# A change to a kernel

A Trainium2 kernel in raw Bass. Each change is traced through the code before it is run; then its result is given, and at the end why.

## The inputs

The reference program's inputs, by name, type and shape:

~~~text
x: float32 [4, 1024, 256]
ctx_1024: float32 [4, 64, 256]
L0_attn_W_qkv: float32 [256, 768]
L0_attn_b_qkv: float32 [768]
L0_attn_W_out: float32 [256, 256]
L0_attn_b_out: float32 [256]
L0_xattn_Wq: float32 [256, 256]
L0_xattn_bq: float32 [256]
L0_xattn_Wk: float32 [256, 256]
L0_xattn_bk: float32 [256]
L0_xattn_Wv: float32 [256, 256]
L0_xattn_bv: float32 [256]
L0_xattn_Wo: float32 [256, 256]
L0_xattn_bo: float32 [256]
L0_ffn_W_fc: float32 [1024, 256]
L0_ffn_ln_w: float32 [1024]
L0_ffn_ln_b: float32 [1024]
L0_ffn_W_proj: float32 [256, 1024]
~~~

## The kernel

This version passes the check below. Parts that the changes do not touch are left out, as marked.

~~~python
from contextlib import ExitStack
import concourse.bass as bass
from concourse import mybir
F32 = mybir.dt.float32
BF16 = mybir.dt.bfloat16
F32R = mybir.dt.float32r
ALU = mybir.AluOpType
ACT = mybir.ActivationFunctionType
AX = mybir.AxisListType
P = 128
B, S, E = 4, 1024, 256
H, D = 16, 16
CTX = 64
F = 1024
T = B * S
CH = 512
NCH = T // CH
BLK = CH // P
KT = E // P
HG = 4
NG = H // HG
GROUPS = B * NG
KB = S // P
QC = S // CH
MSLOTS = 66
UNITS = QC * KB
MAXT = UNITS * 4
PARTS = 2
SLOTS_Q = (0, 0, 1)
SLOTS_K = (0, 1, 0)
STRIPS = 2
# ... lines 32 to 38 stand in the diff
ABS_EPS = 1e-6
RING_PHASE = (("s", 2, 0), ("q2", 1, 0), ("s", 3, 0), ("s", 4, 0), ("s", 5, 0), ("s", 6, 0), ("out", 0, 1), ("out", 1, 1),
# ... lines 41 to 43 left out
PHASES = range(-2, NCH + 2)
# ... lines 45 to 62 stand in the diff
    x_v = x.rearrange("(c b p) e -> c p b e", b=BLK, p=P)
    out_v = out.rearrange("(c b p) e -> c p b e", b=BLK, p=P)
    ctx = ExitStack()
    with ctx:
        def sb(name, shape, dt=F32, where=ctx):
            return where.enter_context(nc.sbuf_tensor(name, shape, dt))
        def sem(name):
            return ctx.enter_context(nc.semaphore(name))
        ps = ctx.enter_context(nc.psum_tensor("ps", [P, 8, 512], F32))
        ident = sb("ident", [P, P])
        head_mask = sb("head_mask", [P, 8])
        half_mask = sb("half_mask", [P, 2])
# ... lines 75 to 78 left out
        b_out = sb("b_out", [P, E])
        b_q2 = sb("b_q2", [P, 2])
        b_k2 = sb("b_k2", [P, 2])
        b_v2 = sb("b_v2", [P, E])
        b_o2 = sb("b_o2", [P, E])
        ln_w = sb("ln_w", [P, HT])
        ln_b = sb("ln_b", [P, HT])
# ... lines 86 to 125 stand in the diff
        mt = sb("mt", [PARTS * 16, P], F32, ab)
        ab.close()
        on_raw = sb("on_raw", [P, KT, CH])
        r_raw = sb("r_raw", [P, KT, CH])
        onT = sb("onT", [P, KT, CH])
        x_in = sb("x_in", [P, BLK, E])
# ... lines 132 to 134 left out
        x2 = sb("x2", [P, BLK, E])
        x2_f = sb("x2_f", [P, 2, BLK, E])
        xn_1 = sb("xn_1", [P, BLK, E])
        xn_2 = sb("xn_2", [P, BLK, E])
        xn2T = sb("xn2T", [P, KT, CH])
        xn3T = sb("xn3T", [P, 2, KT, CH])
        q2T = sb("q2T", [P, KT, CH])
        nmx = sb("nmx", [P, 2 * BLK, 8])
        pe_ = sb("pe_", [P, 2 * BLK, CH])
        pT = sb("pT", [P, 2, 4, CH])
        psum = sb("psum", [P, 2 * BLK, 8])
        rsum = sb("rsum", [P, 2 * BLK, 8])
        o2T = sb("o2T", [P, KT, CH])
        gl = sb("gl", [P, 2, F])
        fstats = sb("fstats", [P, 2, 2, 6])
        fmv = sb("fmv", [P, 2, 2])
        fveps = sb("fveps", [P, 2])
        frstd = sb("frstd", [P, 2])
        xhat = sb("xhat", [P, BLK, F])
        fT = sb("fT", [P, 2, 2, CH])
# ... lines 155 to 160 stand in the diff
        x_loaded = sem("x_loaded")
        stats_done = sem("stats_done")
        mv_ready = sem("mv_ready")
        veps_done = sem("veps_done")
        rstd_ready = sem("rstd_ready")
        xn_ready = sem("xn_ready")
        tr_done = sem("tr_done")
# ... lines 168 to 174 stand in the diff
        parts_written = sem("parts_written")
# ... lines 176 to 182 stand in the diff
        m_split = sem("m_split")
        m_transposed = sem("m_transposed")
        m_copied = sem("m_copied")
        m_loaded = sem("m_loaded")
        st_done = sem("st_done")
        exp_done = sem("exp_done")
        pv_done = sem("pv_done")
        o_copied = sem("o_copied")
        o_written = sem("o_written")
# ... lines 192 to 245 left out
        def load_group(queue, b, g, loaded):
            for slots, base, dst in ((SLOTS_Q, 0, Qs[g]), (SLOTS_K, E, Ks[g])):
                for i, part in enumerate(slots):
                    rows = qk_scratch[part, base + g * HG * D:base + (g + 1) * HG * D, bass.ts(b, S)]
                    heads = rows.rearrange("(j r d) t -> r d j t", r=STRIPS, d=D)
# ... lines 251 to 287 stand in the diff
                    row = (j % STRIPS) * STRIP + STACK
                    sp.dma_start(Qs[g][row:row + PARTS, j // STRIPS, qc * CH:(qc + 1) * CH], mt[8 * j:8 * (j + 1), :]).then_inc(m_loaded, 16)
            def sums(scratch, b):
                return scratch[b].rearrange("h c (s q) -> (h c s) q", q=SQ)
            def r_write(b):
                sp.dma_start(sums(r_scratch, b), s_c[:, b, :]).then_inc(r_written, 16)
            def load_o(b, qc):
                sp.dma_start(on_raw[:], o_scratch[b * QC + qc].rearrange("(k p) t -> p k t", p=P)).then_inc(on_loaded, 16)
# ... lines 296 to 307 left out
            def phase_b(b, last):
                for g in range(NG):
                    G = b * NG + g
                    if last and g == 0:
                        sp.wait_ge(o_written, O_WRITES * 2 * NG * (B - 1))
                        for i in range(B - 1):
                            sp.dma_start(s_c[:, i, :], sums(s_scratch, i)).then_inc(s_loaded, 16)
                    m_rows(2 * G + 1, g, 1)
                    if last and g == NG - 1:
                        sp.wait_ge(recip_done, 1)
                        for i in range(B - 1):
                            r_write(i)
                        sp.wait_ge(r_written, 16 * (B - 1))
                        load_o(0, 0)
                        load_xc(0)
                    o_write(G, b, g, 0)
                    if not (last and g == NG - 1):
                        m_rows(2 * G + 2, (g + 1) % NG, 0)
# ... lines 326 to 332 stand in the diff
                sp.dma_start(out_v[c], xo[:]).then_inc(out_written, 16)
            for c in range(NCH):
                if c >= 4:
                    write_out(c - 4)
                if c == 2:
                    sp.wait_ge(recip_done, 2)
                    r_write(B - 1)
                    sp.wait_ge(r_written, 16 * B)
                if c + 1 < NCH:
                    sp.wait_ge(o_normed, c + 1)
                    load_o((c + 1) // QC, (c + 1) % QC)
                    sp.wait_ge(xb_ready, c + 1)
                    load_xc(c + 1)
            for c in range(NCH - 4, NCH):
                write_out(c)
# ... lines 348 to 354 stand in the diff
            pool.memset(msp[:], 0.0).then_inc(const_set, 1)
            pool.wait_ge(const_set, 4)
            def make_rstd(n, par=0):
                pool.wait_ge(mv_ready, n + 1)
# ... lines 359 to 390 stand in the diff
                pool.wait_ge(on_loaded, 16 * (1 + KT) * (c + 1))
                if c:
                    pool.wait_ge(out_done, 2 * c)
                pool.tensor_tensor(onT[:], on_raw[:], r_raw[:], ALU.mult).then_inc(o_normed, 1)
# ... lines 395 to 449 left out
            for c in PHASES:
# ... lines 451 to 464 left out
                    rstd_f(c - 1, blk)
# ... lines 466 to 481 stand in the diff
                    act.wait_ge(tr_done, 2 * c + k + 1)
                    act.activation(xnT_a[:, par, k, :], ps[:, k, :], ACT.Copy).then_inc(xT_copied, 1)
            def part1(c, m):
                act.wait_ge(qk_mm_done, 4 * c + m + 1)
                if m == 0:
# ... lines 487 to 515 stand in the diff
                    act.activation(prob[:, par, h].rearrange("p a q -> p (a q)"),
# ... lines 517 to 544 stand in the diff
                act.wait_ge(t2_done, 2 * c + k + 1)
                if c:
                    act.wait_ge(q2_done, 2 * c)
                act.activation(xn2T[:, k, :], ps[:, BANK["t2", c, k], :], ACT.Copy).then_inc(t2_copied, 1)
            def q2_copy(c, m):
# ... lines 550 to 554 left out
                act.activation(q2T[:, m, :], ps[:, BANK["q2", c, m], :], ACT.Identity,
                               scale=float(D) ** -0.5, bias=b_q2[:, m:m + 1]).then_inc(q2_copied, 1)
# ... lines 557 to 610 left out
            for c in PHASES:
# ... lines 612 to 645 left out
                o2_copy(c, 1)
# ... lines 647 to 654 stand in the diff
                dve.wait_ge(stats_done, n + 1)
                dve.tensor_copy(touch[:], stats[:, par, 0, 0:1])
                for blk in range(BLK):
                    i = dve.bn_aggr(mv[:, par, blk, :], stats[:, par, blk, :])
                i.then_inc(mv_ready, 1)
            def ln_apply(n, src, dst, par=0):
                dve.wait_ge(rstd_ready, n + 1)
                for blk in range(BLK):
                    i = dve.tensor_scalar(dst[:, blk, :], src[:, blk, :], mv[:, par, blk, 0:1], rstd[:, par, blk:blk + 1],
                                          ALU.subtract, ALU.mult)
# ... lines 665 to 701 stand in the diff
                reduce_early(3)
                for m in range(4):
                    rest1(c, m)
                    reduce_early(4 + m)
# ... lines 706 to 747 stand in the diff
            reciprocals(0, 0, B - 1)
            dve.wait_ge(c_weights, C_LOADS)
            n = 0
            dve.wait_ge(prep_mm, 1)
            for m in range(KT):
                src = ps[:, 5, m * B * CTX:(m + 1) * B * CTX].rearrange("p (b t) -> p b t", b=B)
# ... lines 754 to 756 left out
            i.then_inc(prep_done, 1)
# ... lines 758 to 760 left out
            for b in range(B):
# ... lines 762 to 769 left out
                i.then_inc(prep_done, 1)
                n += 1
                dve.wait_ge(prep_done, n)
            dve.wait_ge(prep_mm, 4)
            dve.tensor_scalar(thr[:, 0, :], ps[:, 5, 0:2], 1.0 / (E * F), ABS_EPS, ALU.mult, ALU.add).then_inc(prep_done, 1)
            n += 1
            dve.wait_ge(prep_done, n)
            dve.tensor_scalar(thr[:, 1, :], thr[:, 0, :], 0.5, None, ALU.mult)
# ... lines 778 to 787 stand in the diff
                                         scalar=thr[:, 1, i:i + 1], in1=neg,
# ... lines 789 to 796 stand in the diff
            def add_b_f():
                dve.wait_ge(prep_mm, 5)
                dve.tensor_copy(b_f[:], ps[:, 6, 0:E]).then_inc(prep_done, 1)
# ... lines 800 to 982 left out
        def _(pe):
            def mm(o, lhsT, rhs, k, n, **kw):
                return pe.matmul(o, lhsT, rhs, start=(k == 0), stop=(k == n - 1), **kw)
# ... lines 986 to 1002 left out
            def a_qk(c, m, par, first):
                if not first:
                    pe.wait_ge(parts_ready, 4 * c + m - 3)
                for k in range(KT):
                    i = mm(ps[:, 4 + m, :], w_qkv[:, k, m * P:(m + 1) * P], xnT_a[:, par, k, :], k, KT)
                i.then_inc(qk_mm_done, 1)
# ... lines 1009 to 1055 stand in the diff
                                   w_k2[:, k, m * P:(m + 1) * P], ctx_dup[:, k, :, 0, :], k, KT)
                elif n <= 2:
                    for b in (2 * n - 2, 2 * n - 1):
                        for k in range(KT):
                            i = mm(ps[:, 5 + n, (b % 2) * E:(b % 2 + 1) * E],
# ... lines 1061 to 1165 stand in the diff
                if (kind, c, i) in BEFORE:
                    kind0, c0, i0 = BEFORE[kind, c, i]
                    reader, per_chunk = freed[kind0]
# ... lines 1169 to 1332 left out
    rows = np.arange(P)[:, None]
# ... lines 1334 to 1355 left out
~~~

## The check

Each version is built for the chip and then run in the instruction-level simulator with its race detector on. The run must end, and the outputs must be finite and agree with the reference within bounds. A version can fail by a data race, a semaphore race, a deadlock, NaN or inf, wrong values, a read of memory that it has not written, or a refusal by the build. The simulator fills memory that was never written with NaN and refuses most reads of bytes that still belong to an earlier tile.

## Change 1, to the kernel above

~~~diff
--- before.py
+++ after.py
@@ -32,7 +32,9 @@
 STRIP = P // STRIPS
 STACK = len(SLOTS_Q) * D
 ROWS = STACK + PARTS
-GROUP_LOADS = 16 * (2 * len(SLOTS_Q) * STRIPS + 1)
+GROUP_LOADS = 16 * 2 * len(SLOTS_Q) * STRIPS
+VCOL = D + 1
+V_ALL = T // P * H * VCOL
 HT = F // P
 PAIRS = H // 2
 LN_EPS = 1e-5
@@ -45,18 +47,34 @@
 RING = [(kind, c + off, i) for c in PHASES for kind, i, off in RING_PHASE if 0 <= c + off < NCH]
 BANK = {tile: n % 4 for n, tile in enumerate(RING)}
 BEFORE = {tile: RING[n - 4] for n, tile in enumerate(RING) if n >= 4}
-C_LOADS = 16 * (2 * KT + 7 + 9)
+C_LOADS = 16 * (2 * KT + 5 + 9)
+F_LOADS = 16 * 2
 O_WRITES = 16 * (HG + 1)
-EARLY = 4
+EARLY = 3
+EARLY_TILES = 8 * (NCH - EARLY)
+LEAD = 56
+LAST_ROWS = GROUPS * UNITS - 13
+TILES = GROUPS * MAXT
+HALF = MAXT // 2
+HALVES = 2 * GROUPS
 PREP_STEPS = 2 + 2 * B + 2 + 4 + 2
 SQ = QC * CH * H // P
-def max_slot(t):
-    return t + (t >= 8) + (t >= 40)
-M_SLOTS = (41, 8)
+def max_place(t):
+    group, i = divmod(t, MAXT)
+    qc, i = divmod(i, HALF)
+    pair, blk, half, strip = i // 16, i // 4 % 4, i // 2 % 2, i % 2
+    return group, qc, 2 * pair + strip, blk, half
+MAX_RING = []
+for t in range(EARLY_TILES, TILES):
+    if t % HALF == EARLY_TILES % HALF:
+        MAX_RING.append(("rows", t // HALF - 1))
+    MAX_RING.append(("tile", t))
+MAX_RING.append(("rows", HALVES - 1))
+MAX_BANK = {use: 5 + n % 3 for n, use in enumerate(MAX_RING)}
+MAX_BEFORE = {use: MAX_RING[n - 3] for n, use in enumerate(MAX_RING) if n >= 3}
 def build(nc, x, ctxT, wqkv, bqk, bv, wout, bout, wqT, bq2, wkT, bk2, wvT, bv2, woT, bo2,
           wfcT, lnw, lnb, wpT, ident_in, head_mask_in, half_mask_in, out):
     qk_scratch = nc.dram_tensor("qk_scratch", (PARTS, 2 * E, T), F32, kind="Internal").ap()
-    v_scratch = nc.dram_tensor("v_scratch", (B, NG, P, KB, P), F32, kind="Internal").ap()
     o_scratch = nc.dram_tensor("o_scratch", (NCH, E, CH), F32, kind="Internal").ap()
     s_scratch = nc.dram_tensor("s_scratch", (B, H, QC, CH), F32, kind="Internal").ap()
     r_scratch = nc.dram_tensor("r_scratch", (B, H, QC, CH), F32, kind="Internal").ap()
@@ -86,40 +104,39 @@
         w_out = sb("w_out", [P, KT, E])
         w_q2 = sb("w_q2", [P, KT, E])
         w_o2 = sb("w_o2", [P, KT, E])
-        t_fc = sb("t_fc", [P, KT, F])
-        t_p = sb("t_p", [P, HT, E])
+        lb = sb("lb", [P, HT, P])
         b_f = sb("b_f", [P, E])
         s_c = sb("s_c", [P, B, SQ])
         abs_sum = sb("abs_sum", [P, 2])
         thr = sb("thr", [P, 3, 2])
-        kbd = sb("kbd", [P, B, KT * 8 * CTX])
-        vbd = sb("vbd", [P, B, PAIRS, 2 * D])
         touch = sb("touch", [P, 1])
         eps = sb("eps", [P, 4])
         stats = sb("stats", [P, 2, BLK, 6])
         mv = sb("mv", [P, 2, BLK, 2])
         veps = sb("veps", [P, 2, BLK])
         rstd = sb("rstd", [P, 2, BLK])
+        with ExitStack() as a_only:
+            xa = sb("xa", [P, 2, BLK, E], F32, a_only)
+            xn_a = sb("xn_a", [P, BLK, E], F32, a_only)
+            xnT_a = sb("xnT_a", [P, 2, KT, CH], F32, a_only)
+            w_qkv = sb("w_qkv", [P, KT, 3 * E], F32, a_only)
+            parts = sb("parts", [P, 4, PARTS, CH], F32, a_only)
+        t_fc = sb("t_fc", [P, KT, F])
+        t_p = sb("t_p", [P, HT, E])
+        kbd = sb("kbd", [P, B, KT * 8 * CTX])
+        vbd = sb("vbd", [P, B, PAIRS, 2 * D])
         ab = ctx.enter_context(ExitStack())
-        xa = sb("xa", [P, BLK, E], F32, ab)
-        xn_a = sb("xn_a", [P, BLK, E], F32, ab)
-        xnT_a = sb("xnT_a", [P, 2, KT, CH], F32, ab)
-        w_qkv = sb("w_qkv", [P, KT, 3 * E], F32, ab)
+        ot = sb("ot", [P, CH], F32, ab)
+        prob = sb("prob", [P, 2, 2, 2, CH], F32, ab)
+        Qs = [sb(f"Qs{i}", [P, HG // STRIPS, S], F32, ab) for i in range(NG)]
+        Ks = [sb(f"Ks{i}", [P, HG // STRIPS, S], F32, ab) for i in range(NG)]
+        V_all = sb("V_all", [P, V_ALL + D], F32, ab)
         w_fc = sb("w_fc", [P, KT, F], F32, ab)
         w_p = sb("w_p", [P, HT, E], F32, ab)
         w_k2 = sb("w_k2", [P, KT, E], F32, ab)
         w_v2 = sb("w_v2", [P, KT, E], F32, ab)
         ctx_dup = sb("ctx_dup", [P, KT, B, 2, CTX], F32, ab)
         v2b = sb("v2b", [P, E], F32, ab)
-        vx = sb("vx", [P, BLK, H, 32], F32, ab)
-        Qs = [sb(f"Qs{i}", [P, HG // STRIPS, S], F32, ab) for i in range(NG)]
-        Ks = [sb(f"Ks{i}", [P, HG // STRIPS, S], F32, ab) for i in range(NG)]
-        Vs = [sb(f"Vs{i}", [P, KB, P], F32, ab) for i in range(NG)]
-        a_only = ab.enter_context(ExitStack())
-        parts = sb("parts", [P, 4, PARTS, CH], F32, a_only)
-        a_only.close()
-        prob = sb("prob", [P, 2, 2, 2, CH], F32, ab)
-        ot = sb("ot", [P, CH], F32, ab)
         maxes = sb("maxes", [P, 2, 16, 2], F32, ab)
         mrow = sb("mrow", [P, 16], F32, ab)
         msp = sb("msp", [P, P], F32, ab)
@@ -155,6 +172,7 @@
         xo = sb("xo", [P, BLK, E])
         a_weights = sem("a_weights")
         c_weights = sem("c_weights")
+        f_weights = sem("f_weights")
         const_set = sem("const_set")
         ones_set = sem("ones_set")
         abs_summed = sem("abs_summed")
@@ -168,7 +186,6 @@
         xT_copied = sem("xT_copied")
         v_mm_done = sem("v_mm_done")
         v_copied = sem("v_copied")
-        v_written = sem("v_written")
         qk_mm_done = sem("qk_mm_done")
         part1_done = sem("part1_done")
         parts_ready = sem("parts_ready")
@@ -176,7 +193,7 @@
         prep_mm = sem("prep_mm")
         prep_done = sem("prep_done")
         group_loaded = [sem(f"group_loaded{i}") for i in range(NG)]
-        first_loaded = [sem(f"first_loaded{i}") for i in range(NG - 1)]
+        first_loaded = [sem("first_loaded")]
         max_mm_done = sem("max_mm_done")
         max_reduced = sem("max_reduced")
         m_step = sem("m_step")
@@ -251,37 +268,23 @@
                     for r in range(STRIPS):
                         lo = r * STRIP + i * D
                         queue.dma_start(dst[lo:lo + D, :, :], heads[r]).then_inc(loaded[g], 16)
-            queue.dma_start(Vs[g][:], v_scratch[b, g]).then_inc(loaded[g], 16)
         @block.sync
         def _(sp):
             for n, (t, d) in enumerate(((ident, ident_in), (w_qkv, wqkv.rearrange("(k p) n -> p k n", p=P)),
                                         (b_qk, bqk), (b_v, bv.partition_broadcast(P)))):
                 sp.dma_start(t[:], d).then_inc(a_weights, 16)
-            def phase_a(c, last):
-                b, kb = c // 2, (c % 2) * BLK
-                sp.wait_ge(v_copied, 2 * c + 2)
-                for g in range(NG):
-                    sp.dma_start(v_scratch[b, g, :, bass.ds(kb, BLK), :],
-                                 vx[:, :, g * HG:(g + 1) * HG, :].rearrange("p b h d -> p b (h d)")
-                                 ).then_inc(v_written, 16)
+            def phase_a(c):
                 for m in range(4):
                     sp.wait_ge(parts_ready, 4 * c + m + 1)
                     sp.dma_start(qk_scratch[:, m * P:(m + 1) * P, bass.ts(c, CH)].rearrange("s p t -> p s t"),
                                  parts[:, m]).then_inc(parts_written, 16)
-            phase_a(0, False)
-            with sp.Fori(1, 3) as c:
-                phase_a(c, False)
+            phase_a(0)
+            phase_a(1)
             sp.wait_ge(const_set, 4 + NG)
-            for g in range(3):
-                c = 3 + g
-                sp.wait_ge(v_written, 16 * NG * c)
-                sp.wait_ge(parts_written, 16 * 4 * c)
-                load_group(sp, 0, g, first_loaded)
-                phase_a(c, False)
-            with sp.Fori(6, NCH) as c:
-                phase_a(c, False)
-            sp.wait_ge(v_written, 16 * NG * NCH)
-            sp.wait_ge(parts_written, 16 * 4 * NCH)
+            sp.wait_ge(parts_written, 16 * 4 * 2)
+            load_group(sp, 0, 0, first_loaded)
+            for c in range(2, NCH):
+                phase_a(c)
             def m_rows(f, g, qc):
                 sp.wait_ge(m_copied, f + 1)
                 for j in range(HG):
@@ -326,7 +329,7 @@
                     o_write(G, b, g, 1)
             for b in range(B):
                 phase_b(b, b == B - 1)
-            sp.wait_ge(o_written, O_WRITES * 2 * GROUPS)
+            sp.wait_ge(o_written, O_WRITES * HALVES)
             sp.dma_start(s_c[:, B - 1, :], sums(s_scratch, B - 1)).then_inc(s_loaded, 16)
             def write_out(c):
                 sp.wait_ge(out_added, 2 * c + 2)
@@ -348,7 +351,8 @@
             sp.wait_ge(out_written, 16 * NCH)
         @block.gpsimd
         def _(pool):
-            pool.dma_start(xa[:], x_v[0]).then_inc(x_loaded, 16)
+            pool.dma_start(xa[:, 0], x_v[0]).then_inc(x_loaded, 16)
+            pool.dma_start(xa[:, 1], x_v[1]).then_inc(x_loaded, 16)
             pool.memset(ones[:], 1.0).then_inc(const_set, 1)
             pool.memset(mhalf[:], -0.5).then_inc(const_set, 1)
             pool.memset(eps[:], LN_EPS).then_inc(const_set, 1)
@@ -359,32 +363,24 @@
                 pool.tensor_tensor(veps[:, par], mv[:, par, :, 1], eps[:], ALU.add).then_inc(veps_done, 1)
                 pool.wait_ge(veps_done, n + 1)
                 pool.tensor_tensor(rstd[:, par], veps[:, par], mhalf[:], ALU.pow).then_inc(rstd_ready, 1)
-            def phase_a(c):
-                make_rstd(c + 1)
-                pool.wait_ge(xn_ready, c + 2)
-                if not (isinstance(c, int) and c == NCH - 2):
-                    pool.dma_start(xa[:], x_v[c + 2]).then_inc(x_loaded, 16)
-            make_rstd(0)
-            pool.wait_ge(xn_ready, 1)
-            pool.dma_start(xa[:], x_v[1]).then_inc(x_loaded, 16)
             for g in range(NG):
                 pool.wait_ge(const_set, 4 + g)
                 pool.memset(Ks[g][:], 1.0).then_inc(const_set, 1)
             pool.wait_ge(const_set, 4 + NG)
-            phase_a(0)
-            with pool.Fori(1, NCH - 2) as c:
-                phase_a(c)
-            phase_a(NCH - 2)
-            pool.wait_ge(v_written, 16 * NG * NCH)
+            for c in range(NCH):
+                make_rstd(c)
+                if c + 2 < NCH:
+                    pool.wait_ge(xn_ready, c + 1)
+                    pool.dma_start(xa[:, c % 2], x_v[c + 2]).then_inc(x_loaded, 16)
+                if c == 5:
+                    pool.wait_ge(parts_written, 16 * 4 * 2)
+                    load_group(pool, 0, 1, group_loaded)
+            load_group(pool, 0, 2, group_loaded)
+            load_group(pool, 0, 3, group_loaded)
             pool.wait_ge(parts_written, 16 * 4 * NCH)
-            def phase_b(b, last):
-                for g in range(NG):
-                    if not last or g == 0:
-                        if b or g:
-                            pool.wait_ge(pv_done, UNITS * (b * NG + g))
-                        load_group(pool, b + (g + 3) // NG, (g + 3) % NG, group_loaded)
-            for b in range(B):
-                phase_b(b, b == B - 1)
+            for G in range(GROUPS - NG):
+                pool.wait_ge(pv_done, UNITS * (G + 1))
+                load_group(pool, G // NG + 1, G % NG, group_loaded)
             def normalise(c):
                 if not 0 <= c < NCH:
                     return
@@ -466,16 +462,6 @@
                 x_plus_b(c + 2)
         @block.scalar
         def _(act):
-            for h in range(2):
-                for k in range(KT):
-                    act.dma_start(ctx_dup[:, k, :, h, :],
-                                  ctxT[k * P:(k + 1) * P, :].rearrange("p (b t) -> p b t", b=B)).then_inc(c_weights, 16)
-            for t, d in ((w_out, wout), (w_q2, wqT), (w_k2, wkT), (w_v2, wvT), (w_o2, woT), (w_fc, wfcT), (w_p, wpT)):
-                act.dma_start(t[:], d.rearrange("(k p) n -> p k n", p=P)).then_inc(c_weights, 16)
-            for t, d in ((b_q2, bq2), (b_k2, bk2), (ln_w, lnw), (ln_b, lnb), (head_mask, head_mask_in),
-                         (half_mask, half_mask_in), (b_out, bout.partition_broadcast(P)),
-                         (b_v2, bv2.partition_broadcast(P)), (b_o2, bo2.partition_broadcast(P))):
-                act.dma_start(t[:], d).then_inc(c_weights, 16)
             act.wait_ge(a_weights, 16 * 4)
             def xT_copy(c, par):
                 for k in range(KT):
@@ -487,29 +473,40 @@
                     act.wait_ge(parts_written, 16 * 4 * c)
                 act.activation(parts[:, m, 0, :].bitcast(F32R), ps[:, 4 + m, :], ACT.Identity,
                                bias=b_qk[:, m:m + 1]).then_inc(part1_done, 1)
-            def phase_a(c, par, last=False):
+            def load_f_weights():
+                act.dma_start(w_fc[:], wfcT.rearrange("(k p) n -> p k n", p=P)).then_inc(f_weights, 16)
+                act.dma_start(w_p[:], wpT.rearrange("(k p) n -> p k n", p=P)).then_inc(f_weights, 16)
+            def load_c_weights():
+                for h in range(2):
+                    for k in range(KT):
+                        act.dma_start(ctx_dup[:, k, :, h, :],
+                                      ctxT[k * P:(k + 1) * P, :].rearrange("p (b t) -> p b t", b=B)).then_inc(c_weights, 16)
+                for t, d in ((w_out, wout), (w_q2, wqT), (w_k2, wkT), (w_v2, wvT), (w_o2, woT)):
+                    act.dma_start(t[:], d.rearrange("(k p) n -> p k n", p=P)).then_inc(c_weights, 16)
+                for t, d in ((b_q2, bq2), (b_k2, bk2), (ln_w, lnw), (ln_b, lnb), (head_mask, head_mask_in),
+                             (half_mask, half_mask_in), (b_out, bout.partition_broadcast(P)),
+                             (b_v2, bv2.partition_broadcast(P)), (b_o2, bo2.partition_broadcast(P))):
+                    act.dma_start(t[:], d).then_inc(c_weights, 16)
+            xT_copy(0, 0)
+            for c in range(NCH):
                 part1(c, 0)
-                if not last:
-                    xT_copy(c + 1, 1 - par)
+                if c + 1 < NCH:
+                    xT_copy(c + 1, (c + 1) % 2)
                 for m in range(1, 4):
                     part1(c, m)
-            xT_copy(0, 0)
-            phase_a(0, 0)
-            with act.Fori(1, NCH - 1, 2) as c:
-                phase_a(c, 1)
-                phase_a(c + 1, 0)
-            phase_a(NCH - 1, 1, True)
-            junk = vx[:].rearrange("p b h d -> p (b h d)")
-            act.wait_ge(v_written, 16 * NG * NCH)
-            act.wait_ge(c_weights, C_LOADS)
+                if c == 4:
+                    load_f_weights()
+            load_c_weights()
+            junk = prob[:, 1].rearrange("p h a q -> p (h a q)")
+            act.wait_ge(f_weights, F_LOADS)
             for i, w in enumerate((w_fc, w_p)):
                 act.wait_ge(abs_summed, i)
                 act.activation(junk, w[:].rearrange("p k n -> p (k n)"), ACT.Abs,
                                accum_out=abs_sum[:, i:i + 1]).then_inc(abs_summed, 1)
-            def m_copy(f, qc):
+            def m_copy(f):
                 act.wait_ge(m_transposed, f + 1)
                 act.wait_ge(m_loaded, 16 * HG * f)
-                act.activation(mt[:].bitcast(F32R), ps[0:PARTS * 16, 5 + M_SLOTS[qc] % 3, 0:P], ACT.Copy).then_inc(m_copied, 1)
+                act.activation(mt[:].bitcast(F32R), ps[0:PARTS * 16, MAX_BANK["rows", f], 0:P], ACT.Copy).then_inc(m_copied, 1)
             def exps(U, par):
                 for h in range(2):
                     act.wait_ge(st_done, 2 * U + h + 1)
@@ -517,28 +514,20 @@
                                    ps[:, 2 * h:2 * h + 2, :].rearrange("p a q -> p (a q)"),
                                    ACT.Exp).then_inc(exp_done, 1)
             act.wait_ge(abs_summed, 2)
-            m_copy(0, 0)
+            m_copy(0)
             exps(0, 0)
-            def phase_b(b, last):
-                for g in range(NG):
-                    G = b * NG + g
-                    end = last and g == NG - 1
-                    for s in range(UNITS):
-                        U = G * UNITS + s
-                        if s == 2:
-                            m_copy(2 * G + 1, 1)
-                        if s == 10 and not end:
-                            m_copy(2 * G + 2, 0)
-                        if not (end and s == UNITS - 1):
-                            act.wait_ge(pv_done, U)
-                            exps(U + 1, (s + 1) % 2)
-                        if s % KB == KB - 1:
-                            qc = s // KB
-                            act.wait_ge(pv_done, U + 1)
-                            act.wait_ge(o_written, O_WRITES * (2 * G + qc))
-                            act.activation(ot[:], ps[:, 4, :], ACT.Copy).then_inc(o_copied, 1)
-            for b in range(B):
-                phase_b(b, b == B - 1)
+            for U in range(GROUPS * UNITS):
+                if U % KB == 4 and U // KB + 1 < HALVES - 1:
+                    m_copy(U // KB + 1)
+                if U == LAST_ROWS:
+                    m_copy(HALVES - 1)
+                if U + 1 < GROUPS * UNITS:
+                    act.wait_ge(pv_done, U)
+                    exps(U + 1, (U + 1) % 2)
+                if U % KB == KB - 1:
+                    act.wait_ge(pv_done, U + 1)
+                    act.wait_ge(o_written, O_WRITES * (U // KB))
+                    act.activation(ot[:], ps[:, 4, :], ACT.Copy).then_inc(o_copied, 1)
             def t2_copy(c, k):
                 if not 0 <= c < NCH:
                     return
@@ -647,8 +636,11 @@
                 c_exp(c + 1, 0)
         @block.vector
         def _(dve):
-            dve.memset(vx[:, :, :, D:32], float(E) ** 0.5).then_inc(ones_set, 1)
-            def ln_stats(n, src, par=0):
+            values = V_all[:, 0:V_ALL].rearrange("p (b h d) -> p b h d", b=T // P, h=H)
+            dve.memset(values[:, :, :, D:VCOL], float(E) ** 0.5).then_inc(ones_set, 1)
+            dve.memset(V_all[:, V_ALL:], 0.0).then_inc(ones_set, 1)
+            def ln_stats(n, src):
+                par = 0
                 for blk in range(BLK):
                     i = dve.bn_stats(stats[:, par, blk, :], src[:, blk, :])
                 i.then_inc(stats_done, 1)
@@ -665,37 +657,52 @@
                 i.then_inc(xn_ready, 1)
             def a_stats(c):
                 dve.wait_ge(x_loaded, 16 * (c + 1))
-                ln_stats(c, xa)
+                ln_stats(c, xa[:, c % 2])
             def a_apply(c):
                 dve.wait_ge(tr_done, 2 * c)
-                ln_apply(c, xa, xn_a)
+                ln_apply(c, xa[:, c % 2], xn_a)
             def v_copy(c, i):
-                if i == 0:
-                    dve.wait_ge(v_written, 16 * NG * c)
                 dve.wait_ge(v_mm_done, 2 * c + i + 1)
-                dve.tensor_tensor(vx[:, 2 * i:2 * i + 2, :, 0:D],
+                dve.tensor_tensor(values[:, BLK * c + 2 * i:BLK * c + 2 * i + 2, :, 0:D],
                                   ps[:, 2, :].rearrange("p (b h d) -> p b h d", b=2, h=H),
                                   b_v[:].rearrange("p (b h d) -> p b h d", b=1, h=H).broadcast_to([P, 2, H, D]),
                                   ALU.add).then_inc(v_copied, 1)
-            def reduce_tile(G, t, early=False):
-                dve.wait_ge(max_mm_done, MAXT * G + t + 1)
-                qc, i = divmod(t, MAXT // 2)
-                dve.tensor_reduce(maxes[:, qc, i // 2, i % 2:i % 2 + 1], ps[:, 3 if early else 5 + max_slot(t) % 3, :], AX.X,
-                                  ALU.max).then_inc(max_reduced, 1)
+            def reduce_tile(t):
+                dve.wait_ge(max_mm_done, t + 1)
+                group, qc, j, blk, half = max_place(t)
+                dve.tensor_reduce(maxes[:, qc, j * BLK + blk, half:half + 1],
+                                  ps[:, 3 if t < EARLY_TILES else MAX_BANK["tile", t], :], AX.X, ALU.max).then_inc(max_reduced, 1)
+                if t >= HALF and t % HALF < 3:
+                    split_max(t // HALF - 1, t % HALF)
+            def split_max(f, step):
+                qc = f % 2
+                halves = msp[:, 0:PARTS * 16].rearrange("p (j s k) -> p j s k", j=HG, s=PARTS)
+                row = mrow[:].rearrange("p (j k) -> p j k", j=HG)
+                if step == 0:
+                    dve.wait_ge(max_reduced, HALF * (f + 1))
+                    dve.tensor_tensor(mrow[:], maxes[:, qc, :, 0], maxes[:, qc, :, 1], ALU.max).then_inc(m_step, 1)
+                elif step == 1:
+                    dve.wait_ge(m_step, 2 * f + 1)
+                    dve.wait_ge(m_transposed, f)
+                    dve.tensor_scalar(halves[:, :, 0, :].bitcast(F32R), row, -1.0, None, ALU.mult).then_inc(m_step, 1)
+                elif step == 2:
+                    dve.wait_ge(m_step, 2 * f + 2)
+                    dve.scalar_tensor_tensor(out=halves[:, :, 1, :].bitcast(F32R), in0=row, scalar=-1.0, in1=halves[:, :, 0, :],
+                                             op0=ALU.mult, op1=ALU.subtract).then_inc(m_split, 1)
             def rest1(c, m):
                 dve.wait_ge(part1_done, 4 * c + m + 1)
                 dve.scalar_tensor_tensor(out=parts[:, m, 1, :].bitcast(F32R), in0=ps[:, 4 + m, :], scalar=b_qk[:, m:m + 1],
                                          in1=parts[:, m, 0, :], op0=ALU.add, op1=ALU.subtract).then_inc(parts_ready, 1)
-            def phase_a(c, last=False, early=None):
+            def phase_a(c):
                 def reduce_early(k):
-                    if early is not None:
-                        reduce_tile(0, early + k, True)
-                if not last:
+                    if c >= EARLY:
+                        reduce_tile(8 * (c - EARLY) + k)
+                if c + 1 < NCH:
                     a_stats(c + 1)
                 reduce_early(0)
                 v_copy(c, 0)
                 reduce_early(1)
-                if not last:
+                if c + 1 < NCH:
                     a_apply(c + 1)
                 v_copy(c, 1)
                 reduce_early(2)
@@ -706,42 +713,13 @@
             a_stats(0)
             a_apply(0)
             dve.wait_ge(a_weights, 16 * 4)
-            dve.wait_ge(ones_set, 1)
-            phase_a(0)
-            with dve.Fori(1, EARLY) as c:
+            dve.wait_ge(ones_set, 2)
+            for c in range(NCH):
                 phase_a(c)
-            for c in range(EARLY, NCH):
-                phase_a(c, c == NCH - 1, 8 * (c - EARLY))
-            def split_max(f, qc, step):
-                halves = msp[:, 0:PARTS * 16].rearrange("p (j s k) -> p j s k", j=HG, s=PARTS)
-                row = mrow[:].rearrange("p (j k) -> p j k", j=HG)
-                if step == 0:
-                    dve.wait_ge(max_reduced, (MAXT // 2) * (f + 1))
-                    dve.tensor_tensor(mrow[:], maxes[:, qc, :, 0], maxes[:, qc, :, 1], ALU.max).then_inc(m_step, 1)
-                elif step == 1:
-                    dve.wait_ge(m_step, 2 * f + 1)
-                    dve.wait_ge(m_transposed, f)
-                    dve.tensor_scalar(halves[:, :, 0, :].bitcast(F32R), row, -1.0, None, ALU.mult).then_inc(m_step, 1)
-                elif step == 2:
-                    dve.wait_ge(m_step, 2 * f + 2)
-                    dve.scalar_tensor_tensor(out=halves[:, :, 1, :].bitcast(F32R), in0=row, scalar=-1.0, in1=halves[:, :, 0, :],
-                                             op0=ALU.mult, op1=ALU.subtract).then_inc(m_split, 1)
-            def max_pass(G, start=0):
-                for t in range(start, MAXT):
-                    reduce_tile(G, t)
-                    if t % (MAXT // 2) < 3:
-                        if t >= MAXT // 2:
-                            split_max(2 * G, 0, t - MAXT // 2)
-                        else:
-                            split_max(2 * G - 1, 1, t)
-            max_pass(0, MAXT // 2)
-            def phase_b(b, last):
-                for g in range(NG - 1 if last else NG):
-                    max_pass(b * NG + g + 1)
-            for b in range(B):
-                phase_b(b, b == B - 1)
+            for t in range(EARLY_TILES, TILES):
+                reduce_tile(t)
             for step in range(3):
-                split_max(2 * GROUPS - 1, 1, step)
+                split_max(HALVES - 1, step)
             def reciprocals(n, lo, hi):
                 dve.wait_ge(s_loaded, 16 * hi)
                 dve.reciprocal(s_c[:, lo:hi, :], s_c[:, lo:hi, :]).then_inc(recip_done, 1)
@@ -778,10 +756,11 @@
             dve.tensor_scalar(thr[:, 2, :], thr[:, 0, :], -0.5, None, ALU.mult).then_inc(prep_done, 1)
             n += 1
             dve.wait_ge(prep_done, n)
-            neg = vx[:].rearrange("p b h d -> p (b h d)")
+            dve.wait_ge(f_weights, F_LOADS)
+            neg = Ks[0][:].rearrange("p a t -> p (a t)")
             for i, (w, ternary) in enumerate(((w_fc, t_fc), (w_p, t_p))):
                 wf = w[:].rearrange("p k n -> p (k n)")
-                dve.tensor_scalar(neg, wf, thr[:, 2, i:i + 1], None, ALU.is_lt).then_inc(prep_done, 1)
+                dve.tensor_scalar(neg.bitcast(F32R), wf, thr[:, 2, i:i + 1], None, ALU.is_lt).then_inc(prep_done, 1)
                 n += 1
                 dve.wait_ge(prep_done, n)
                 dve.scalar_tensor_tensor(out=ternary[:].rearrange("p k n -> p (k n)").bitcast(F32R), in0=wf,
@@ -789,8 +768,7 @@
                                          op0=ALU.is_gt, op1=ALU.subtract).then_inc(prep_done, 1)
                 n += 1
                 dve.wait_ge(prep_done, n)
-            dve.tensor_tensor(vx[:, 0:2].rearrange("p b h d -> p (b h d)").rearrange("p (t c) -> p t c", t=HT),
-                              ln_b[:, :, None].broadcast_to([P, HT, P]),
+            dve.tensor_tensor(lb[:], ln_b[:, :, None].broadcast_to([P, HT, P]),
                               ones[:, None, :].broadcast_to([P, HT, P]), ALU.mult).then_inc(prep_done, 1)
             n += 1
             assert n == PREP_STEPS - 1
@@ -1009,47 +987,45 @@
             def stack(src, j, rows, cols):
                 lo = (j % STRIPS) * STRIP
                 return src[lo:lo + rows, j // STRIPS, cols].bitcast(F32R)
-            def early_tile(t):
-                j, blk, half = t // 8, (t % 8) // 2, t % 2
-                if t:
-                    pe.wait_ge(max_reduced, t)
-                pe.matmul(ps[:, 3, :], stack(Qs[0], j, STACK, slice(blk * P, (blk + 1) * P)),
-                          stack(Ks[0], j, STACK, slice(half * 512, (half + 1) * 512)),
+            def score_tile(bank, t):
+                group, qc, j, blk, half = max_place(t)
+                g, q0 = group % NG, qc * CH + blk * P
+                pe.matmul(ps[:, bank, :], stack(Qs[g], j, STACK, slice(q0, q0 + P)),
+                          stack(Ks[g], j, STACK, slice(half * 512, (half + 1) * 512)),
                           start=True, stop=True).then_inc(max_mm_done, 1)
-            def phase_a(c, par, last=False, early=None):
+            def phase_a(c):
                 def tile(k):
-                    if early is not None:
-                        early_tile(early + k)
-                first = isinstance(c, int) and c == 0
+                    if c >= EARLY:
+                        t = 8 * (c - EARLY) + k
+                        if t:
+                            pe.wait_ge(max_reduced, t)
+                        score_tile(3, t)
+                par = c % 2
+                if c == EARLY:
+                    pe.wait_ge(first_loaded[0], GROUP_LOADS)
                 tile(0)
                 a_v(c, par, 0)
                 tile(1)
-                a_qk(c, 0, par, first)
+                a_qk(c, 0, par, c == 0)
                 tile(2)
                 a_v(c, par, 1)
-                if not last:
+                if c + 1 < NCH:
                     a_transpose(c + 1)
                 for m in range(1, 4):
                     tile(2 + m)
-                    a_qk(c, m, par, first)
+                    a_qk(c, m, par, c == 0)
                 tile(6)
                 tile(7)
             pe.wait_ge(a_weights, 16 * 4)
             pe.wait_ge(const_set, 4)
             a_transpose(0)
-            phase_a(0, 0)
-            phase_a(1, 1)
-            with pe.Fori(2, EARLY, 2) as c:
-                phase_a(c, 0)
-                phase_a(c + 1, 1)
-            pe.wait_ge(first_loaded[0], GROUP_LOADS)
-            for c in range(EARLY, NCH):
-                phase_a(c, c % 2, c == NCH - 1, 8 * (c - EARLY))
+            for c in range(NCH):
+                phase_a(c)
             def prepare(n):
                 if n == 0:
                     pe.wait_ge(c_weights, C_LOADS)
-                    pe.wait_ge(max_reduced, MAXT * GROUPS)
-                    pe.wait_ge(m_copied, 2 * GROUPS)
+                    pe.wait_ge(max_reduced, TILES)
+                    pe.wait_ge(m_copied, HALVES)
                     for m in range(KT):
                         for k in range(KT):
                             i = mm(ps[:, 5, m * B * CTX:(m + 1) * B * CTX].rearrange("p (b t) -> p b t", b=B),
@@ -1061,105 +1037,77 @@
                                    ctx_dup[:, k, b, :, :].rearrange("p c t -> p (c t)"), w_v2[:, k, :], k, KT)
                 elif n == 4:
                     pe.wait_ge(prep_done, PREP_STEPS - 1)
-                    lb = vx[:, 0:2].rearrange("p b h d -> p (b h d)")
                     for t in range(HT):
-                        i = mm(ps[:, 6, 0:E], lb[:, t * P:(t + 1) * P], t_p[:, t, :], t, HT)
+                        i = mm(ps[:, 6, 0:E], lb[:, t, :], t_p[:, t, :], t, HT)
                 else:
                     pe.wait_ge(abs_summed, 2)
                     pe.wait_ge(prep_done, 1)
                     i = pe.matmul(ps[:, 5, 0:2], ones[:], abs_sum[:], start=True, stop=True)
                 i.then_inc(prep_mm, 1)
-            pe.wait_ge(parts_ready, 4 * NCH)
-            def slot_free(G, k, first):
-                k -= 3
-                if k in M_SLOTS:
-                    f = 2 * G + (0 if k == M_SLOTS[0] else -1)
-                    if not (first and k == M_SLOTS[1]):
-                        pe.wait_ge(m_copied, f + 1)
-                elif k >= 0:
-                    t = [max_slot(t) for t in range(MAXT)].index(k)
-                    pe.wait_ge(max_reduced, MAXT * G + t + 1)
-                elif not first:
-                    pe.wait_ge(max_reduced, MAXT * G + k + 1)
-            def max_tile(G, g, t, first=False):
-                qc, i = divmod(t, MAXT // 2)
-                j, blk, half = i // 8, (i % 8) // 2, i % 2
-                q0 = qc * CH + blk * P
-                slot_free(G, max_slot(t), first)
-                pe.matmul(ps[:, 5 + max_slot(t) % 3, :], stack(Qs[g], j, STACK, slice(q0, q0 + P)),
-                          stack(Ks[g], j, STACK, slice(half * 512, (half + 1) * 512)),
-                          start=True, stop=True).then_inc(max_mm_done, 1)
-            def max_transpose(G, f, qc, last=False):
-                k = M_SLOTS[qc]
-                if last:
-                    pe.wait_ge(max_reduced, MAXT * GROUPS)
-                else:
-                    slot_free(G, k, False)
+            def max_bank(kind, n):
+                if (kind, n) in MAX_BEFORE:
+                    kind0, n0 = MAX_BEFORE[kind, n]
+                    pe.wait_ge(max_reduced if kind0 == "tile" else m_copied, n0 + 1)
+                return MAX_BANK[kind, n]
+            def max_tile(t):
+                if t >= TILES:
+                    return
+                if t % HALF == EARLY_TILES % HALF:
+                    max_transpose(t // HALF - 1)
+                if t % MAXT == 0:
+                    b, g = divmod(t // MAXT, NG)
+                    pe.wait_ge(group_loaded[g], GROUP_LOADS * (b + (g > 0)))
+                score_tile(max_bank("tile", t), t)
+            def max_transpose(f):
+                r = max_bank("rows", f)
                 pe.wait_ge(m_split, f + 1)
-                pe.transpose(ps[:, 5 + k % 3, 0:P], msp[:], ident[:]).then_inc(m_transposed, 1)
-            def scores(U, g, s, h, free=True):
-                qc, kb = divmod(s, KB)
-                if free:
+                pe.transpose(ps[:, r, 0:P], msp[:], ident[:]).then_inc(m_transposed, 1)
+            def scores(U, h):
+                group, s = divmod(U, UNITS)
+                if group == NG * B:
+                    return
+                g, (qc, kb) = group % NG, divmod(s, KB)
+                if kb == 0 and h == 0:
+                    pe.wait_ge(m_loaded, 16 * HG * (U // KB + 1))
+                if U:
                     pe.wait_ge(exp_done, 2 * U + h - 1)
-                for j in (2 * h, 2 * h + 1):
+                for j in ((1, 0), (2, 3))[h]:
                     i = pe.matmul(ps[:, j, :], stack(Ks[g], j, ROWS, slice(kb * P, (kb + 1) * P)),
                                   stack(Qs[g], j, ROWS, slice(qc * CH, (qc + 1) * CH)), start=True, stop=True)
                 i.then_inc(st_done, 1)
-            def values(G, g, U, s):
-                qc, kb = divmod(s, KB)
+            def values(U):
+                group, s = divmod(U, UNITS)
+                b, g = divmod(group, NG)
+                kb = s % KB
                 pe.wait_ge(exp_done, 2 * U + 2)
-                if kb == 0:
-                    pe.wait_ge(o_copied, 2 * G + qc)
+                if kb == 0 and U:
+                    pe.wait_ge(o_copied, U // KB)
                 for j in range(HG):
-                    i = pe.matmul(ps[32 * j:32 * j + 32, 4, :], Vs[g][:, kb, 32 * j:32 * j + 32],
-                                  prob[:, s % 2, j // 2, j % 2, :], start=(kb == 0), stop=(kb == KB - 1))
+                    v = ((b * KB + kb) * H + g * HG + j) * VCOL
+                    i = pe.matmul(ps[32 * j:32 * j + 32, 4, :], V_all[:, v:v + 32],
+                                  prob[:, U % 2, j // 2, j % 2, :], start=(kb == 0), stop=(kb == KB - 1))
                 i.then_inc(pv_done, 1)
-            pe.wait_ge(const_set, 4 + NG)
-            for t in range(MAXT // 2, MAXT):
-                if t == 40:
-                    max_transpose(0, 0, 0)
-                max_tile(0, 0, t, True)
-            pe.wait_ge(m_loaded, 16 * HG)
-            scores(0, 0, 0, 0, False)
-            scores(0, 0, 0, 1, False)
-            def phase_b(b, last):
-                for g in range(NG):
-                    G = b * NG + g
-                    end = last and g == NG - 1
-                    g1 = (g + 1) % NG
-                    for s in range(UNITS):
-                        U = G * UNITS + s
-                        if s == 0 and not end:
-                            if isinstance(b, int) and b == 0 and 1 <= g1 < NG - 1:
-                                pe.wait_ge(first_loaded[g1], GROUP_LOADS)
-                            else:
-                                pe.wait_ge(group_loaded[g1], GROUP_LOADS * (b + (g1 == NG - 1) + (g + 1) // NG))
-                        if s == 2:
-                            max_transpose(G + 1, 2 * G + 1, 1, end)
-                        if s == 10 and not end:
-                            max_transpose(G + 1, 2 * G + 2, 0)
-                        if s == KB - 1:
-                            pe.wait_ge(m_loaded, 16 * HG * (2 * G + 2))
-                        if s == UNITS - 1 and not end:
-                            pe.wait_ge(m_loaded, 16 * HG * (2 * G + 3))
-                        for h in range(2):
-                            if not end:
-                                max_tile(G + 1, g1, 4 * s + h)
-                            if not (end and s == UNITS - 1):
-                                nxt = (g1, 0) if s == UNITS - 1 else (g, s + 1)
-                                scores(U + 1, nxt[0], nxt[1], h)
-                        if not end:
-                            max_tile(G + 1, g1, 4 * s + 2)
-                        values(G, g, U, s)
-                        if end and 3 <= s < 7:
-                            prepare(s - 3)
-                        if not end:
-                            max_tile(G + 1, g1, 4 * s + 3)
-            for b in range(B):
-                phase_b(b, b == B - 1)
-            pe.wait_ge(o_copied, 2 * GROUPS)
-            pe.wait_ge(max_reduced, MAXT * GROUPS)
-            pe.wait_ge(m_copied, 2 * GROUPS)
+            pe.wait_ge(parts_ready, 4 * NCH)
+            for t in range(EARLY_TILES, LEAD):
+                max_tile(t)
+            scores(0, 0)
+            scores(0, 1)
+            for U in range(GROUPS * UNITS):
+                t = LEAD + 4 * U
+                if U == LAST_ROWS:
+                    max_transpose(HALVES - 1)
+                max_tile(t)
+                scores(U + 1, 0)
+                max_tile(t + 1)
+                scores(U + 1, 1)
+                max_tile(t + 2)
+                values(U)
+                if LAST_ROWS < U <= LAST_ROWS + 4:
+                    prepare(U - LAST_ROWS - 1)
+                max_tile(t + 3)
+            pe.wait_ge(o_copied, HALVES)
+            pe.wait_ge(max_reduced, TILES)
+            pe.wait_ge(m_copied, HALVES)
             freed = {"t2": (t2_copied, 2), "q2": (q2_copied, 2), "s": (exp2_done, 8), "pt": (pt_copied, 8), "val": (o2_copied, 2),
                      "o2": (x2_added, 2), "out": (x1_added, 2), "t3": (t3_low, 2)}
             def x_bank(kind, c, i):
~~~

### Trace

1. The hunks in order.
- Constants: `GROUP_LOADS` becomes 16*2*3*2=192 without the V load. `VCOL`=17, `V_ALL`=32*16*17=8704, `EARLY`=3, `EARLY_TILES`=40, `LEAD`=56, `LAST_ROWS`=243, and `MAX_RING` is placed on PSUM banks 5 to 7. `v_scratch` goes.
- SBUF: a new `lb`. An `a_only` block (`xa`, `xn_a`, `xnT_a`, `w_qkv`, `parts`) closes before `t_fc`, `t_p`, `kbd`, `vbd`. Then `ab` starts with `ot`, `prob`, `Qs`, `Ks`, `V_all`.
- Semaphores: `f_weights` is added, `v_written` is removed, and `first_loaded` has one entry.
- SP: `phase_a` is unrolled, the V writes are dropped, group 0 loads after chunk 1, and both final waits are dropped.
- Pool: `xa` has two slots. Groups 1 to 3 load on Pool, then one loop covers the rest.
- ACT: weight loads move later, `junk` is `prob[:, 1]`, and one loop covers all units.
- DVE: values go straight into `V_all`, `split_max` is folded into `reduce_tile`, and `neg` is `Ks[0]`.
- PE: the max ring, `max_tile`, `scores` and `values` are rewritten.

2. SBUF offsets, counted per partition from the point where `a_only` opens.
- `xa` 0..8192, `xn_a` ..12288, `xnT_a` ..20480, `w_qkv` ..26624, `parts` ..43008.
- After the close: `t_fc` 0..8192, `t_p` ..16384, `kbd` (4*1024*4) ..32768, `vbd` (4*8*32*4) ..36864.
- `ab`: `ot` 36864..38912, `prob` 38912..55296, `Qs` ..88064, `Ks` ..120832, `V_all` (8720*4=34880) ..155712, `w_fc` and `w_p` ..172096, the rest to about 182 KB decimal.
- Permanent tiles below add roughly 19 to 20 KB. That is about 202,000 against about 212,800 bytes, so space does not look like the failure.

3. Max ring: does it block? MAXT=64 and HALF=32.
- At t=40, 40%32=8, so `("rows", 0)` takes bank 5 and tile 40 takes bank 6.
- `max_transpose(0)` waits `m_split` 1. DVE issues that at t=34, inside phase A, so it arrives.
- `max_transpose(1)` comes at t=72, which is unit U=4. ACT calls `m_copy(1)` at U=4, before `exps(5)`. PE passes the transpose before scores of unit 5, so there is no cycle.
- Tiles end with 1023 at U=241. The last rows 31 come at U=243, before unit 248 needs them.
- No deadlock shows.

4. Group loads.
- `max_tile(64)` waits `group_loaded[1]` >= 192*(0+1).
- Group 0 of batch 1 waits 192*1, which Pool's loop issues at G=0 after `pv_done` 16.
- For the last batch, g=3, b=3, the wait is 192*4: one initial load plus three in the loop. The counts agree.
- Group loads of batch 0 read chunks 0 and 1. SP holds chunk 2's writes until `parts_written` reaches 128, so Pool's wait for 128 cannot be met by other increments.

5. `V_all` reads of 32 columns.
- The last start is 8704-17=8687, ending at 8719, inside 8720. The pad is zeroed by the second memset.
- Columns 17 to 31 are the next heads' finite values, and they feed output rows beyond the 16 values and the sum.
- DVE writes all values before its last `parts_ready` increment, which PE awaits. This closes.

6. `neg` on `Ks[0]`: 2*1024=2048 elements, equal to `w_fc`'s 2048 and `w_p`'s 2048. Group 12 is the last user of `Ks[0]` and ends with unit 207. The DVE preparation waits `prep_mm`, issued after U=243. It closes.

7. `junk` is `prob[:, 1]`, at 47104..55296. That lies above `parts`' end at 43008, so the Abs passes touch no live A buffer.

8. What of `prob[:, 0]`? Its h=0 half is 38912..43008. `parts[:, 3]` starts at 26624+3*4096=38912 and ends at 43008, so the bytes are identical.
- The last reader is SP's chunk-7 DMA: `sp.dma_start(qk_scratch[...], parts[:, m]).then_inc(parts_written, 16)` with m=3.
- The writer is ACT's `exps(0, 0)`, which waits only `st_done` 1.
- PE's `scores(0, 0)` waits `m_loaded` 64 and earlier `parts_ready` 32. `parts_ready` counts DVE's writes, not the DMA.
- `m_loaded` counts a later SP DMA. The Trainium skill's DMA page says completion is not FIFO per issuing engine, so that count does not show that the earlier DMA has read its bytes.
- The removed `sp.wait_ge(parts_written, 16 * 4 * NCH)` had stood before the row loads. The only remaining wait for 512 is Pool's, after it loads groups 2 and 3. It precedes the loads for later groups and orders nothing for unit 0.
- The printed lines leave this pair unordered. By timing, sixteen max tiles lie between, so the values would probably survive.

9. Phase C tiles on top of `ab`. After `ab.close()` the next allocation is `on_raw`, at 36864..40960. Then come `r_raw` ..45056, `onT` ..49152, `x_in` ..53248. These cover `ot` and most of `prob`. Before the change the same bytes were `xa`, `xn_a` and `xnT_a`, dead by then. Are they loaded while phase B still runs?
- In SP's `phase_b` with `last and g == NG - 1`: `sp.wait_ge(recip_done, 1)`, then `load_o(0, 0)` and `load_xc(0)`, and only afterwards `o_write(G, b, g, 0)`.
- `recip_done` 1 comes from DVE's `reciprocals(0, 0, B - 1)` after `split_max(31, 2)`. Beyond the `s_loaded` wait for the first three batches' sums, that needs only tile 1023 (U=241) and earlier rows.
- ACT meanwhile goes on with `exps(U + 1, ...)` into `prob` up to unit 255, and PE reads `prob` in `values(U)`.
- `load_o(0, 0)` writes `on_raw[:]`, covering all of `ot`, with no wait on `pv_done` or `o_written` for the last group.
- The half ending at U=247 has ACT writing `ps[:, 4, :]` into `ot`, and SP reading `ot` in an `o_write` issued after the load. The half at U=255 writes `ot` again over the loaded `on_raw`.
- So a DMA write into `on_raw` and ACT writes to `ot` and `prob` share bytes with no semaphore between them. Chunk 0 would also lose loaded data: its normalisation takes `on_raw`, part of which later holds the last exponentials.
- The body of `load_xc` is left out. The `on_raw` load in `load_o` is printed and is enough.

10. Weighing. The forecast is a data race. The first met is the chunk-7 read of `parts[:, 3]` against the first exponential into `prob[:, 0]`. If a queue's order masked that one, `on_raw` over live `ot` and `prob` remains on every schedule, and would also give wrong values without a detector. No build refusal or deadlock showed.

Verdict before the run: it fails with a data race (chance of passing: 7 in 100).

### Result

The version failed with a semaphore race.

~~~text
SemaphoreRace: DVE (I-4126) waits for semaphore $106 x_loaded >= 16, which can be met by Pool (I-565) (incremented it to 16) and also by Pool (I-566) (incremented it to 32): on hardware the wait may pass after either.
~~~

## Trying a fix

DVE's wait for `x_loaded` >= 16 is `a_stats(0)`. The change made Pool issue `x_v[0]` into `xa[:, 0]` and `x_v[1]` into `xa[:, 1]` back to back, both on `x_loaded`; these are likely Pool's I-565 and I-566. Engines finish independently, so increments of the second load can fill the count of 16 before the first has landed. The second load is ordered neither after the wait nor after the first load. Later chunks repeat it: the wait for 16 * (c + 1) runs with chunk c + 1 also in flight. The old code issued `x_v[1]` only after `xn_ready` 1. A repair needs one semaphore per `xa` slot, used by all three printed issues and the wait. Holding back the second load would give up the double buffer.

~~~diff
--- before.py
+++ after.py
@@ -178,4 +178,5 @@
         abs_summed = sem("abs_summed")
         x_loaded = sem("x_loaded")
+        x_slots = (x_loaded, sem("x_loaded1"))
         stats_done = sem("stats_done")
         mv_ready = sem("mv_ready")
@@ -352,6 +353,6 @@
         @block.gpsimd
         def _(pool):
-            pool.dma_start(xa[:, 0], x_v[0]).then_inc(x_loaded, 16)
-            pool.dma_start(xa[:, 1], x_v[1]).then_inc(x_loaded, 16)
+            pool.dma_start(xa[:, 0], x_v[0]).then_inc(x_slots[0], 16)
+            pool.dma_start(xa[:, 1], x_v[1]).then_inc(x_slots[1], 16)
             pool.memset(ones[:], 1.0).then_inc(const_set, 1)
             pool.memset(mhalf[:], -0.5).then_inc(const_set, 1)
@@ -372,5 +373,5 @@
                 if c + 2 < NCH:
                     pool.wait_ge(xn_ready, c + 1)
-                    pool.dma_start(xa[:, c % 2], x_v[c + 2]).then_inc(x_loaded, 16)
+                    pool.dma_start(xa[:, c % 2], x_v[c + 2]).then_inc(x_slots[c % 2], 16)
                 if c == 5:
                     pool.wait_ge(parts_written, 16 * 4 * 2)
@@ -657,5 +658,5 @@
                 i.then_inc(xn_ready, 1)
             def a_stats(c):
-                dve.wait_ge(x_loaded, 16 * (c + 1))
+                dve.wait_ge(x_slots[c % 2], 16 * (c // 2 + 1))
                 ln_stats(c, xa[:, c % 2])
             def a_apply(c):
~~~

Each slot's count is 16 * (c // 2 + 1), and the next load of a slot waits for `xn_ready` c + 1, which DVE reaches only after its own wait. That closes the semaphore race at every chunk. The layout faults of steps 8 and 9 are untouched: `prob[:, 0]` over `parts[:, 3]`, and `on_raw` over `ot` and `prob` in the last group. A data race there is expected to show next, so a pass is unlikely. Chance of passing: 7 in 100.

The patched version failed with a data race.

~~~text
RaceCondition: Single-core race (core 0)
WRITE(prob) without proper synchronization with prior op READ(parts) that updates parts_written to 512, but this WRITE only waited on parts_written >= 448. The prior op is SDMA packets on HWDGE queue of SP (qSPDynamicHW) engines 0,1,2,3,4,5,6,7,8,9,10,11,12,13,14,15 (#47 on engine 0).
Prior Instruction I-133 :  SP DMACopy wait:S[parts_ready]>=32 out=[dt.float32@qk_scratch_set+1576448:[[4096, 128], [2097152, 2], [1, 512]]] in=[dt.float32@parts_set+3072:[[4096, 128], [512, 2], [1, 512]]] queue=qSPDynamicHW mode=Copy oob_is_err=True cce_op=AluOpType.bypass single_packet=False ant_dge_precooked=True  update:S[parts_written]+=16
Current Instruction I-1369 : ACT Activation wait:S[st_done]>=1 out=[dt.float32@prob_set:[[4096, 128], [1, 1024]]] in=[dt.float32@ps_set:[[4096, 128], [1, 1024]], 0, 1, 0] func=ActivationFunctionType.Exp  update:S[exp_done]++1
~~~

### A second try, on top of the first

The first fault is gone; the run now shows the one it hid, in step 8. I-133 is SP's last read of `parts`, bringing `parts_written` to 512. I-1369 is `exps(0, 0)` writing `prob`; ACT had waited only for 448, and `st_done` >= 1 does not supply the rest. The change put `prob` at 38912, inside `parts` (26624 to 43008). Step 9 stands too: `on_raw`, `r_raw` and `onT` start where `ab` starts, and `load_o(0, 0)` precedes the last writes to `ot` and `prob`. A wait on ACT would cure only the first. The layout must put live tiles above `parts`, and tiles dead by the last group can go under the phase C loads. `lb` and `s_c`, both written late, fill the 6144 bytes up to 43008; `Qs` then opens `ab`, `prob` follows `Ks`, and `ot` follows `v2b`.

~~~diff
--- before.py
+++ after.py
@@ -105,7 +105,5 @@
         w_q2 = sb("w_q2", [P, KT, E])
         w_o2 = sb("w_o2", [P, KT, E])
-        lb = sb("lb", [P, HT, P])
         b_f = sb("b_f", [P, E])
-        s_c = sb("s_c", [P, B, SQ])
         abs_sum = sb("abs_sum", [P, 2])
         thr = sb("thr", [P, 3, 2])
@@ -126,9 +124,10 @@
         kbd = sb("kbd", [P, B, KT * 8 * CTX])
         vbd = sb("vbd", [P, B, PAIRS, 2 * D])
+        lb = sb("lb", [P, HT, P])
+        s_c = sb("s_c", [P, B, SQ])
         ab = ctx.enter_context(ExitStack())
-        ot = sb("ot", [P, CH], F32, ab)
-        prob = sb("prob", [P, 2, 2, 2, CH], F32, ab)
         Qs = [sb(f"Qs{i}", [P, HG // STRIPS, S], F32, ab) for i in range(NG)]
         Ks = [sb(f"Ks{i}", [P, HG // STRIPS, S], F32, ab) for i in range(NG)]
+        prob = sb("prob", [P, 2, 2, 2, CH], F32, ab)
         V_all = sb("V_all", [P, V_ALL + D], F32, ab)
         w_fc = sb("w_fc", [P, KT, F], F32, ab)
@@ -138,4 +137,5 @@
         ctx_dup = sb("ctx_dup", [P, KT, B, 2, CTX], F32, ab)
         v2b = sb("v2b", [P, E], F32, ab)
+        ot = sb("ot", [P, CH], F32, ab)
         maxes = sb("maxes", [P, 2, 16, 2], F32, ab)
         mrow = sb("mrow", [P, 16], F32, ab)
~~~

The permanent tiles after `a_only` now total 36864 + 4096 + 2048 = 43008, exactly its size, so no `ab` tile touches `parts` and the space total is unchanged. The early phase C loads fall on `Qs[0]` and `Qs[1]`, last read for groups 12 and 13; SP reaches them after `m_copied` 32, past those reads. `s_c` and `lb` are written long after `parts_written` 512. The risk is a left-out early phase C writer reaching `Qs[3]`, or another hidden fault. Chance of passing: 66 in 100.

The patched version passed the check.

In this run the simulator reported no race; the version was not run on a chip. Nothing tested the mend for step 9 alone, and its early writers rest partly on left-out lines. The patches cure the two reported faults, and they add no wait. "A repair needs one semaphore per `xa` slot" and "would give up the double buffer" are false: with one semaphore, each load could be held until the load before it has landed, and both slots would stay in use. Holding back `x_v[1]` alone would not be enough, because the later loads share the semaphore in the same way. "must put live tiles above `parts`" is too strong: ACT's wait for 512 would also order that pair.

## Why change 1 failed

The Trainium skill's DMA page says that two DMAs in flight which share a semaphore can fill a count between them; only the full total shows that both have landed. An increment that a wait did not count is safe if it is ordered after the wait, or after the increments that the wait counted. Before the change `pool.wait_ge(xn_ready, 1)` put load 1 after DVE's wait. A chip could be harmed: the page reports stale partitions on trn2, in one test program, from such sharing.

The second fault has a different rule: bytes that an engine instruction such as ACT's takes over from a tile that a DMA reads need that DMA's completion, and a later DMA of the same queue that runs on fewer engines does not give it for the bytes that the other engines move, since it says nothing about the other engines. SP's removed wait for all of `parts_written`, before the row loads, had ordered this pair.

The trace in hindsight. No step visited `x_loaded`. Step 1 noted only that `xa` has two slots and omitted the two adjacent loads; step 4 applied the right question to `parts_written` alone. Setting `dve.wait_ge(x_loaded, 16 * (c + 1))` at c=0 beside two unguarded increments of 16 would have shown the fault, at DVE's first wait, before anything in step 8.

The first try's run confirmed step 8 as traced. Step 9 holds on the printed lines, but no run reported it. The patched version moves both pairs apart: `ab` starts at 43008, the end of `parts`, and the 16384 bytes of `on_raw`, `r_raw`, `onT` and `x_in` lie over `Qs[0]` and `Qs[1]`.

Step 10 ranked step 8 first without checking earlier semaphores, so its forecast, and the verdict, named the wrong kind of failure.

To carry over. When a single-buffered load becomes double-buffered, list all DMAs that can be in flight on its semaphore at each wait; if a later one is ordered neither after that wait nor after the awaited one has landed, a count below the total of all the DMAs issued by then does not prove that the awaited load has landed.
